# Sharing the first multiplies of the down-weight mixes between the Scalar engine and GpSimd, with one progress semaphore per `mix_tmp` slot

A Trainium2 kernel in raw Bass, reviewed for correctness before it was run.

## The reference

~~~python
import numpy as np
import jax
import jax.numpy as jnp
def _softmax(x, axis=-1):
    return jax.nn.softmax(x, axis=axis)
def _gelu(x):
    return jax.nn.gelu(x, approximate=True)
def _silu(x):
    return jax.nn.silu(x)
def _sigmoid(x):
    return jax.nn.sigmoid(x)
def _layernorm(x, axis=-1, eps=1e-05):
    m = jnp.mean(x, axis=axis, keepdims=True)
    v = jnp.var(x, axis=axis, keepdims=True)
    return (x - m) / jnp.sqrt(v + eps)
def _scatter_add(tgt, idx, src, axis=0):
    return tgt.at[idx].add(src)
def _segment_sum(src, seg, n):
    return jax.ops.segment_sum(src, seg, n)
kernel_name = 'mk_xattn_ffn_d1_seqx_r4_b2c291'
def setup_inputs(seed: int=0):
    np.random.seed(seed)
    _w = jnp.asarray
    def _rec_inputs():
        import jax
        import jax.numpy as jnp
        _rk = jax.random.key(seed)
        x = -0.0002928 + 1 * jax.random.normal(jax.random.fold_in(_rk, 1), (32, 128, 256), jnp.float32)
        _lenS = 128 - jax.random.randint(jax.random.fold_in(_rk, 7), (32,), 0, max(1, 128 // 4) + 1, jnp.int32)
        _lenS2 = 128 - jax.random.randint(jax.random.fold_in(_rk, 8), (32,), 0, max(1, 128 // 4) + 1, jnp.int32)
        _ctx_1024P = jax.random.normal(jax.random.fold_in(_rk, 11), (32, 16, 256), jnp.float32)
        _ctx_1024c = jax.random.dirichlet(jax.random.fold_in(_rk, 511), 0.3 * jnp.ones((16,), jnp.float32), (32, 128))
        _ctx_1024t = jnp.einsum('bsk,bkd->bsd', _ctx_1024c, _ctx_1024P)
        _ctx_1024t = _ctx_1024t * jax.lax.rsqrt(jnp.mean(jnp.square(_ctx_1024t)) + 1e-12) * 0.953939
        ctx_1024 = 4.13588e-05 + 0.999923 * (_ctx_1024t + 0.3 * jax.random.normal(jax.random.fold_in(_rk, 611), (32, 128, 256), jnp.float32))
        itok_BxS_8_8191 = jax.random.randint(jax.random.fold_in(_rk, 12), (32, 128), 8, 2048, jnp.int32)
        itok_BxS2_1_8191 = jax.random.randint(jax.random.fold_in(_rk, 13), (32, 128), 1, 2048, jnp.int32)
        _validS = jnp.arange(128)[None, :] < _lenS[:, None]
        _validS2 = jnp.arange(128)[None, :] < _lenS2[:, None]
        _causal = jnp.tril(jnp.ones((128, 128), dtype=bool))
        mask_BxSxS2_if1 = jnp.where(jnp.ones((32, 128, 128), dtype=bool), 1, 0).astype(jnp.int32)
        return (x, ctx_1024, itok_BxS_8_8191, itok_BxS2_1_8191, mask_BxSxS2_if1)
    x, ctx_1024, itok_BxS_8_8191, itok_BxS2_1_8191, mask_BxSxS2_if1 = _rec_inputs()
    def _L0_xattn_setup():
        import jax, jax.numpy as jnp
        import numpy as np
        DIM = 256
        NUM_HEADS = 16
        HEAD_DIM = DIM // NUM_HEADS
        def _slopes(num_heads):
            ratio = 2.0 ** (-8.0 / num_heads)
            return jnp.asarray([ratio ** i for i in range(1, num_heads + 1)], dtype=jnp.float32)
        key = jax.random.key(seed)
        ks = jax.random.split(key, 10)
        b, q_len, k_len = (2, 512, 1024)
        query = jax.random.normal(ks[0], (b, q_len, DIM), dtype=jnp.float32)
        keys = jax.random.normal(ks[1], (b, k_len, DIM), dtype=jnp.float32)
        values = jax.random.normal(ks[2], (b, k_len, DIM), dtype=jnp.float32)
        query_pos = jnp.sort(jax.random.randint(ks[3], (b, q_len), 0, 2048), axis=-1)
        key_pos = jnp.sort(jax.random.randint(ks[4], (b, k_len), 0, 2048), axis=-1)
        mask = jnp.ones((b, q_len, k_len), dtype=jnp.int32)
        lim = float(np.sqrt(6.0 / (DIM + DIM)))
        W_q = jax.random.uniform(ks[5], (DIM, DIM), minval=-lim, maxval=lim, dtype=jnp.float32)
        W_k = jax.random.uniform(ks[6], (DIM, DIM), minval=-lim, maxval=lim, dtype=jnp.float32)
        W_v = jax.random.uniform(ks[7], (DIM, DIM), minval=-lim, maxval=lim, dtype=jnp.float32)
        W_o = jax.random.uniform(ks[8], (DIM, DIM), minval=-lim, maxval=lim, dtype=jnp.float32)
        return {'query': query, 'keys': keys, 'values': values, 'W_q': W_q, 'W_k': W_k, 'W_v': W_v, 'W_o': W_o, 'query_pos': query_pos, 'key_pos': key_pos, 'mask': mask}
    _L0_xattn_all = _L0_xattn_setup()
    _L0_xattn_in = {k: v for k, v in _L0_xattn_all.items() if k in ('W_q', 'W_k', 'W_v', 'W_o')}
    del _L0_xattn_all
    def _L0_ffn_setup():
        import jax, jax.numpy as jnp
        import numpy as np
        D_MODEL = 256
        EXPANSION = 4
        D_HIDDEN = D_MODEL * EXPANSION
        NUM_STAGES = int(np.log2(D_HIDDEN))
        def butterfly(y, weights, dim):
            lead = y.shape[:-1]
            for stage in range(weights.shape[0]):
                s = 2 ** stage
                nb = dim // (2 * s)
                yr = y.reshape(*lead, nb, 2, s)
                a = yr[..., 0, :]
                b = yr[..., 1, :]
                w = weights[stage].reshape(nb, s, 2, 2)
                na = w[..., 0, 0] * a + w[..., 0, 1] * b
                nb2 = w[..., 1, 0] * a + w[..., 1, 1] * b
                y = jnp.stack([na, nb2], axis=-2).reshape(*lead, dim)
            return y
        key = jax.random.key(seed)
        ks = jax.random.split(key, 6)
        B, S = (4, 512)
        x = jax.random.normal(ks[0], (B, S, D_MODEL), jnp.float32)
        W_exp = jax.random.normal(ks[1], (D_MODEL, D_HIDDEN), jnp.float32) * 0.02
        b_exp = jnp.zeros((D_HIDDEN,), jnp.float32)
        up_weights = jax.random.normal(ks[2], (NUM_STAGES, D_HIDDEN // 2, 2, 2), jnp.float32) * 0.02
        up_bias = jnp.zeros((D_HIDDEN,), jnp.float32)
        down_weights = jax.random.normal(ks[3], (NUM_STAGES, D_HIDDEN // 2, 2, 2), jnp.float32) * 0.02
        W_con = jax.random.normal(ks[4], (D_HIDDEN, D_MODEL), jnp.float32) * 0.02
        b_con = jnp.zeros((D_MODEL,), jnp.float32)
        down_bias = jnp.zeros((D_MODEL,), jnp.float32)
        return dict(x=x, W_exp=W_exp, b_exp=b_exp, up_weights=up_weights, up_bias=up_bias, down_weights=down_weights, W_con=W_con, b_con=b_con, down_bias=down_bias)
    _L0_ffn_all = _L0_ffn_setup()
    _L0_ffn_in = {k: v for k, v in _L0_ffn_all.items() if k in ('W_exp', 'b_exp', 'up_weights', 'up_bias', 'down_weights', 'W_con', 'b_con', 'down_bias')}
    del _L0_ffn_all
    return {'x': x, 'ctx_1024': ctx_1024, 'itok_BxS_8_8191': itok_BxS_8_8191, 'itok_BxS2_1_8191': itok_BxS2_1_8191, 'mask_BxSxS2_if1': mask_BxSxS2_if1, 'L0_xattn_W_q': _L0_xattn_in['W_q'], 'L0_xattn_W_k': _L0_xattn_in['W_k'], 'L0_xattn_W_v': _L0_xattn_in['W_v'], 'L0_xattn_W_o': _L0_xattn_in['W_o'], 'L0_ffn_W_exp': _L0_ffn_in['W_exp'], 'L0_ffn_b_exp': _L0_ffn_in['b_exp'], 'L0_ffn_up_weights': _L0_ffn_in['up_weights'], 'L0_ffn_up_bias': _L0_ffn_in['up_bias'], 'L0_ffn_down_weights': _L0_ffn_in['down_weights'], 'L0_ffn_W_con': _L0_ffn_in['W_con'], 'L0_ffn_b_con': _L0_ffn_in['b_con'], 'L0_ffn_down_bias': _L0_ffn_in['down_bias']}
def reference(x, ctx_1024, itok_BxS_8_8191, itok_BxS2_1_8191, mask_BxSxS2_if1, L0_xattn_W_q, L0_xattn_W_k, L0_xattn_W_v, L0_xattn_W_o, L0_ffn_W_exp, L0_ffn_b_exp, L0_ffn_up_weights, L0_ffn_up_bias, L0_ffn_down_weights, L0_ffn_W_con, L0_ffn_b_con, L0_ffn_down_bias):
    import jax
    import jax.numpy as jnp
    def _L0_xattn_ref(query, keys, values, W_q, W_k, W_v, W_o, query_pos, key_pos, mask):
        import jax, jax.numpy as jnp
        import numpy as np
        DIM = 256
        NUM_HEADS = 16
        HEAD_DIM = DIM // NUM_HEADS
        def _slopes(num_heads):
            ratio = 2.0 ** (-8.0 / num_heads)
            return jnp.asarray([ratio ** i for i in range(1, num_heads + 1)], dtype=jnp.float32)
        b, q_len, _ = query.shape
        k_len = keys.shape[1]
        scale = 1.0 / np.sqrt(HEAD_DIM)
        Q = (query @ W_q.T).reshape(b, q_len, NUM_HEADS, HEAD_DIM).transpose(0, 2, 1, 3)
        K = (keys @ W_k.T).reshape(b, k_len, NUM_HEADS, HEAD_DIM).transpose(0, 2, 1, 3)
        V = (values @ W_v.T).reshape(b, k_len, NUM_HEADS, HEAD_DIM).transpose(0, 2, 1, 3)
        scores = jnp.einsum('bhqd,bhkd->bhqk', Q, K) * scale
        dist = (query_pos[:, :, None] - key_pos[:, None, :]).astype(scores.dtype)
        bias = -_slopes(NUM_HEADS)[None, :, None, None] * dist[:, None, :, :]
        scores = scores + bias
        scores = jnp.where(mask[:, None, :, :] == 0, -jnp.inf, scores)
        m = jnp.max(scores, axis=-1, keepdims=True)
        e = jnp.exp(scores - m)
        attn = e / (1.0 + jnp.sum(e, axis=-1, keepdims=True))
        out = jnp.einsum('bhqk,bhkd->bhqd', attn, V)
        out = out.transpose(0, 2, 1, 3).reshape(b, q_len, DIM)
        return out @ W_o.T
    def _L0_ffn_ref(x, W_exp, b_exp, up_weights, up_bias, down_weights, W_con, b_con, down_bias):
        import jax, jax.numpy as jnp
        import numpy as np
        D_MODEL = 256
        EXPANSION = 4
        D_HIDDEN = D_MODEL * EXPANSION
        NUM_STAGES = int(np.log2(D_HIDDEN))
        def butterfly(y, weights, dim):
            lead = y.shape[:-1]
            for stage in range(weights.shape[0]):
                s = 2 ** stage
                nb = dim // (2 * s)
                yr = y.reshape(*lead, nb, 2, s)
                a = yr[..., 0, :]
                b = yr[..., 1, :]
                w = weights[stage].reshape(nb, s, 2, 2)
                na = w[..., 0, 0] * a + w[..., 0, 1] * b
                nb2 = w[..., 1, 0] * a + w[..., 1, 1] * b
                y = jnp.stack([na, nb2], axis=-2).reshape(*lead, dim)
            return y
        h = jnp.einsum('bsd,dh->bsh', x, W_exp) + b_exp
        h = butterfly(h, up_weights, D_HIDDEN)
        h = jax.nn.gelu(h + up_bias, approximate=False)
        h = butterfly(h, down_weights, D_HIDDEN)
        y = jnp.einsum('bsh,hd->bsd', h, W_con) + b_con
        return y + down_bias
    x = x + _L0_xattn_ref(_layernorm(x, axis=-1), ctx_1024, ctx_1024, L0_xattn_W_q, L0_xattn_W_k, L0_xattn_W_v, L0_xattn_W_o, itok_BxS_8_8191, itok_BxS2_1_8191, mask_BxSxS2_if1)
    x = x + _L0_ffn_ref(_layernorm(x, axis=-1), L0_ffn_W_exp, L0_ffn_b_exp, L0_ffn_up_weights, L0_ffn_up_bias, L0_ffn_down_weights, L0_ffn_W_con, L0_ffn_b_con, L0_ffn_down_bias)
    return x
_drawn_inputs = setup_inputs
def setup_inputs(seed=0):
    import zlib
    import numpy as np
    out = dict(_drawn_inputs(seed))
    spreads = {'L0_ffn_b_exp': (0.0, 0.1),
     'L0_ffn_up_bias': (0.0, 0.1),
     'L0_ffn_b_con': (0.0, 0.1),
     'L0_ffn_down_bias': (0.0, 0.1)}
    factors = {}
    for name, (base, spread) in spreads.items():
        noise = np.random.default_rng([zlib.crc32(name.encode()), seed]).standard_normal(out[name].shape)
        drawn = base * np.exp(spread * noise) if base else spread * noise
        out[name] = jnp.asarray(drawn.astype(out[name].dtype))
    for name, factor in factors.items():
        out[name] = (out[name] * factor).astype(out[name].dtype)
    return out
~~~

## The kernel before

This version passed the check below.

Parts that the change does not touch are left out, as marked.

~~~python
from collections import namedtuple
from functools import partial
from contextlib import ExitStack
import concourse.bass as bass
from concourse import mybir
ALU = mybir.AluOpType
ACT = mybir.ActivationFunctionType
AX_X = mybir.AxisListType.X
F32 = mybir.dt.float32
F32R = mybir.dt.float32r
BF16 = mybir.dt.bfloat16
I32 = mybir.dt.int32
P = 128
BATCHES = 32
DM = 256
KD = DM // P
HEADS, HD = 16, 16
HID = 1024
HC = HID // P
GB = 4
G = BATCHES // GB
GT = GB * P
BLOCK_STAGES = 7
MIX_STAGES = 3
PARTS = 3
HH = 8
VW = 32
EPS = 1e-5
MASKED = -(2.0 ** 100)
SCORE_ROWS = 6 * HD + 2 * PARTS
SCORE_ROWS_M = SCORE_ROWS + PARTS
HID_BUFS = 4
LAG = 2
MIX_TMP = 2
STACK_DMAS = 8
FACTOR_AT = [HC * (2 ** (k + 1) - 2) for k in range(BLOCK_STAGES)]
FACTOR_N = HC * (2 ** (BLOCK_STAGES + 1) - 2)
MIX_UP = [(k, blk * 2 * s + sub, blk * 2 * s + sub + s, blk * s + sub)
          for k, s in enumerate((1, 2, 4)) for blk in range(HC // (2 * s)) for sub in range(s)]
MIX_DOWN = [x for k in (2, 1, 0) for x in MIX_UP if x[0] == k]
def build(nc, x, ctx_t, masks, pos, slopes, w_attn, w_exp_t, w_con, up_bias, out_bias,
          up_factors, down_factors, up_mix, down_mix, ones, out):
    part_scr = nc.dram_tensor("part_scr", (2, 2, PARTS, DM, GT), BF16).ap()
    pos_scr = nc.dram_tensor("pos_scr", (2, PARTS, P, GT), BF16).ap()
    max_scr = nc.dram_tensor("max_scr", (GB, PARTS * HEADS, P), BF16).ap()
    with ExitStack() as stack:
        def sb(name, shape, dt=F32):
            return stack.enter_context(nc.sbuf_tensor(name, shape, dt))
        def sem(name):
            return stack.enter_context(nc.semaphore(name))
        def region(name, *lives):
            tensors, size = [], 0
            for n, life in enumerate(lives):
                words = 0
                with ExitStack() as at_start:
                    for m, (shape, dt) in enumerate(life):
                        tensors.append(at_start.enter_context(nc.sbuf_tensor(f"{name}_{n}_{m}", [P, *shape], dt)))
                        count = 1
                        for d in shape:
                            count *= d
                        words += count // 2 if dt == BF16 else count
                size = max(size, words)
            sb(name, [P, size])
            return tensors
        ident = sb("ident", [P, P])
        ident_bf = sb("ident_bf", [P, P], BF16)
# ... lines 67 to 95 left out
        values_1 = sb("values1", [P, GB, HEADS, VW])
        mix_tmp = sb("mix_tmp", [P, MIX_TMP, DM + 1])
        tokens = ((KD, GT), F32R)
        weight = ((KD, DM), F32R)
# ... lines 100 to 118 left out
        q_stack, k_stack, values = [q_stack_0, q_stack_1], [k_stack_0, k_stack_1], [values_0, values_1]
        psum = stack.enter_context(nc.psum_tensor("psum", [P, 8, 512], F32))
        wa_in = [sem(f"wa_in{w}") for w in range(4)]
        pos_in = sem("pos_in")
        all_masks_in, squares_done, least_found, rows_found, masked_full, masked_ready = (
            sem(n) for n in ("all_masks_in", "squares_done", "least_found", "rows_found", "masked_full", "masked_ready"))
        small_in = sem("small_in")
        wc_in = sem("wc_in")
        wet_in = sem("wet_in")
        factors_in = sem("factors_in")
        waits_passed = sem("waits_passed")
        x_in = [sem(f"x_in{r}") for r in range(2)]
        ctx_in = sem("ctx_in")
        mask_in = sem("mask_in")
        ident_ready = sem("ident_ready")
        ones_ready = sem("ones_ready")
        ones_in = [sem(f"ones_in{r}") for r in range(2)]
        w_high = sem("w_high")
        w_split = sem("w_split")
        pos_val, pos_hi, pos_rest, pos_mid, pos_split = (sem(f"pos_{n}") for n in ("val", "hi", "rest", "mid", "split"))
        pos_stored = sem("pos_stored")
        grow = sem("grow")
        pre_full = sem("pre_full")
        pre_free = sem("pre_free")
        mix_first = sem("mix_first")
        mix_out = sem("mix_out")
        made_full = sem("made_full")
        made_high = sem("made_high")
        made_free = sem("made_free")
        bias_ready = sem("bias_ready")
        stats_done, var_done, eps_done, rstd_done, xn_done = (
            sem(f"{n}_done") for n in ("stats", "var", "eps", "rstd", "xn"))
        bank_full = [[sem(f"bank_full{s}{c}") for c in range(2)] for s in range(2)]
        bank_free = [[sem(f"bank_free{s}{c}") for c in range(2)] for s in range(2)]
        pair_full = [sem(f"pair_full{c}") for c in range(2)]
        pair_free = [sem(f"pair_free{c}") for c in range(2)]
        turn_full = sem("turn_full")
        turn_free = sem("turn_free")
        pv_full = sem("pv_full")
        pv_free = sem("pv_free")
        x_high, a_high, ctx_high = (
            sem(n) for n in ("x_high", "a_high", "ctx_high"))
        ctx_split = [sem(f"ctx_split{c}") for c in range(2)]
        part1_done, part2_done, parts_done = (
            sem(n) for n in ("part1_done", "part2_done", "parts_done"))
        parts_stored = [sem(f"{side}_parts_stored") for side in ("q", "k")]
        mask_ready = sem("mask_ready")
        stack_in = [[sem(f"stack_in{r}{half}") for half in range(2)] for r in range(2)]
        m_over, m_zero, m_safe, m_hi, m_rest, m_mid, m_split = (
# ... lines 168 to 183 left out
        FIRST_STEP, LOOP_STEP, LOOP_TURNS, LAST_STEP = -2, 1, 2, G
        BUTTERFLIES = {G - 2: "down mixes", G - 1: "up mixes", G: "products"}
        def stages(step):
            return [g if 0 <= g < G else None for g in (step, step - 1, step + 2, step + 1)]
        SCORE_T = [("exp", 1, 2 * GB), ("max", 0, 0), ("turn_x", 2, 1), ("query", 2, 1)]
        SCORE = [("max", 0, 2 * GB), ("value", 3, 1), ("output", 1, 1)]
        PAIR = [("key", 3, 1), ("attn", 1, 1)]
        def counts(uses):
            table, done = {}, 0
            for step in range(FIRST_STEP, LAST_STEP + 1):
                for name, stage, number in uses:
                    g = stages(step)[stage]
                    if g is not None:
                        table[name, g] = done
                        done += GB if (name, g) == ("max", 0) else number
            return table
        slot_table = [counts(SCORE_T), counts(SCORE)]
        pair_table = counts(PAIR)
        turn_table, turned = {}, 0
        for step in range(FIRST_STEP, LAST_STEP + 1):
            here = [(n, g) for n, g in zip(("rows", "heads"), stages(step)) if g is not None]
            for n, g in here:
                turn_table[n, g] = (turned + (len(here) == 2 and n == "rows"), len(here))
            turned += GB * len(here)
        def at(table, name, g):
            value = table[name, g.start]
            if isinstance(g.turn, int) and g.turn == 0 and isinstance(g.n, int):
                return value
            by = table[name, g.start + 2] - value
            return value + by * g.turn
        def turn_at(name, g, b):
            first, by = turn_table[name, g.start]
            if isinstance(g.n, int):
                return first + by * b
            return first + by * b + 2 * GB * 2 * g.turn
        def wait(eng, s, value):
            if not (isinstance(value, int) and value <= 0):
# ... lines 221 to 227 left out
        def groups(first, turn=0):
            return [None if g is None else Group(g + 2 * turn, g, turn) for g in stages(first)]
        def opening(step):
            for j in range(FIRST_STEP, 0):
                step(None, *groups(j))
        def pipeline(eng, step, begin=0):
            for j in range(begin, LOOP_STEP):
                step(None, *groups(j))
            with eng.Fori(0, LOOP_TURNS) as turn:
                step(None, *groups(LOOP_STEP, turn))
                step(None, *groups(LOOP_STEP + 1, turn))
            for j in range(LOOP_STEP + 2 * LOOP_TURNS, LAST_STEP + 1):
                step(BUTTERFLIES.get(j), *groups(j))
# ... lines 241 to 251 left out
        def norm_apply(dve, g, n, batches=range(GB)):
# ... lines 253 to 255 left out
            for b in batches:
                last = nc.vector.tensor_scalar(xn[:, b, :], xg[:, b, :], mean_var[:, b, 0:1], rstd[:, b:b + 1],
                                               ALU.subtract, ALU.mult)
                if b == GB - 1:
                    last.then_inc(xn_done, 1)
        def norm_rstd(pool, n):
            wait_apart(pool, var_done, n + 1)
            nc.gpsimd.tensor_scalar(var_eps[:, :], mean_var[:, :, 1], EPS, None, ALU.add).then_inc(eps_done, 1)
            wait_apart(pool, eps_done, n + 1)
            nc.gpsimd.tensor_tensor(rstd[:, :], var_eps[:, :], neg_half[:, :], ALU.pow).then_inc(rstd_done, 1)
        T = [psum[:, c, :] for c in range(2)]
        def turn_ffn_tokens(pe, g):
# ... lines 268 to 277 left out
        def split_ffn_tokens(dve, g):
            for c in range(2):
                dve.wait_ge(t_high, 2 * g + c + 1)
                nc.vector.tensor_tensor(xl[:, c, :], T[c], xh[:, c, :].bitcast(F32), ALU.subtract)\
                    .then_inc(t_free[c], 1)
        def mixes():
            for d, (bufs, plan) in ((1, ([mix_spare[:, :, 0:DM], down_a], MIX_DOWN)), (0, ([mix_spare, wet], MIX_UP))):
                for n, (k, a, b, pair) in enumerate(plan):
                    src, dst = bufs[n // 4 % 2], bufs[1 - n // 4 % 2]
                    w = mixw[d][:, k, pair, :]
                    wa0, wb0, wa1, wb1 = (0, 1, 2, 3) if d == 0 else (0, 2, 1, 3)
                    yield src, dst, a, b, a, w[:, wa0:wa0 + 1], w[:, wb0:wb0 + 1]
                    yield src, dst, a, b, b, w[:, wa1:wa1 + 1], w[:, wb1:wb1 + 1]
        PRODUCT_TURNS = (0, 1, 3, 4, 6)
        all_mixes = list(enumerate(mixes()))
        N_MIX = len(all_mixes) // 2
        STAGE_MIX = N_MIX // MIX_STAGES
        DOWN_MIX_TURNS = (0, 0, 0, 0, 4, 9, 14, 19, 24)
        def mix_turn(butterfly, i):
            if butterfly == "down mixes":
                return all_mixes[DOWN_MIX_TURNS[i]:DOWN_MIX_TURNS[i + 1]]
            if butterfly == "up mixes":
                return all_mixes[N_MIX + 3 * i:N_MIX + 3 * (i + 1)]
            return []
        def mix_source_ready(eng, n):
            if n == 0:
                eng.wait_ge(small_in, 48)
                eng.wait_ge(wc_in, 16)
                eng.wait_ge(parts_done, 4 * G)
            elif n == N_MIX:
                eng.wait_ge(pre_free, HC // 2)
            elif n % STAGE_MIX == 0:
                eng.wait_ge(mix_out, n)
        last_block = (BLOCK_STAGES - 1) % 2
        SLOT = [psum[:, 0:2, :], psum[:, 2:4, :]]
        PV, TURN = psum[:, 4, :], psum[:, 5, :]
        PAIR_BANK = [psum[:, 6, :], psum[:, 7, :]]
        HALF_TOKENS = [slice(0, GT // 2), slice(GT // 2, GT)]
        flat = "p a b -> p (a b)"
        made_pieces = [(w1h[:, k, :], w1l[:, k, :]) for k in range(KD)]
        made_pieces += [(blocks[1 - last_block].rearrange(flat), None)]
        made_pieces += [tuple(w[:, c:c + HC // 2, :].rearrange(flat) for w in (w2h, w2l)) for c in (0, HC // 2)]
        def use(s, name, g):
            return at(slot_table[s], name, g)
        def max_use(g, i):
            return (i % 2, use(i % 2, "max", g) + i // 2) if g.start == 0 else (1, use(1, "max", g) + i)
        def bank_is_full(eng, s, name, g, c):
            eng.wait_ge(bank_full[s][c], use(s, name, g) + 1)
        def round_of(g):
            return g.start // 2 + g.turn
        with nc.Block() as block:
            @block.sync
            def _(sp):
# ... lines 331 to 349 left out
                def load_stacks(g, attend, half):
                    r = g.start % 2
                    if half == 0:
# ... lines 353 to 357 left out
                        for side in range(2):
                            wait_apart(sp, parts_stored[side], 32 * (g.n + 1))
                    if attend is not None:
                        wait_apart(sp, bank_full[0][1], use(0, "exp", attend) + GB * (half + 1))
                    tok = HALF_TOKENS[half]
                    for side, st, pieces in ((0, q_stack[r], [(0, 0, 3), (3, 0, 2), (5, 0, 1)]),
                                             (1, k_stack[r], [(0, 0, 3), (3, 1, 2), (5, 2, 1)])):
                        scr = part_scr[r, side].rearrange("a (i h) n -> (a i) h n", h=HEADS)
                        for row, part, n in pieces:
                            if side == 0 or n == 1:
                                src = scr[HD * part:HD * (part + n), :, tok]
                            else:
                                src = scr[None, HD * part:HD * (part + 1), :, tok].to_broadcast([n, HD, HEADS, GT // 2])
                            sp.dma_start(st[HD * row:HD * (row + n), :, tok], src).then_inc(stack_in[r][half], 16)
                        row = 6 * HD + (PARTS if side == 0 else 0)
                        sp.dma_start(st[row:row + PARTS, :, tok], pos_scr[side][:, bass.ds(HEADS * g.n, HEADS), tok])\
                            .then_inc(stack_in[r][half], 16)
                def step(butterfly, maxima, attend, project, value):
                    if attend:
                        store_max(attend, GB - 1)
                    def with_max(store=None, load=None):
                        if maxima and store is not None:
                            store_max(maxima, store)
                        if maxima and load is not None:
                            load_max(maxima, load)
                    if project and project.start + 1 < G:
# ... lines 384 to 435 left out
                sp.dma_start(posi[:], pos).then_inc(pos_in, 16)
                for t, src in ((slope, slopes), (outb, out_bias)):
                    sp.dma_start(t[:], src).then_inc(pos_in, 16)
                sp.dma_start(all_masks.rearrange("p (g b n) -> p g (b n)", g=G, n=P),
                             masks[:, :, 0].rearrange("g p b n -> p g (b n)")).then_inc(all_masks_in, 16)
                for t, src in ((mixw[0], up_mix), (mixw[1], down_mix), (upb, up_bias)):
                    sp.dma_start(t[:], src).then_inc(small_in, 16)
                load_ones(0)
                opening(step)
# ... lines 445 to 449 left out
                for b in range(GB):
                    sp.wait_ge(max_in[b], 16 * G)
            @block.gpsimd
            def _(pool):
                nc.gpsimd.memset(neg_half[:, :], -0.5).then_inc(ident_ready, 1)
                nc.gpsimd.memset(ident[:, :], 0.0).then_inc(ident_ready, 1)
                pool.wait_ge(ident_ready, 2)
                nc.gpsimd.affine_select(out=ident[:, :], in_=ident[:, :], compare_op=ALU.not_equal, fill=1.0,
                                        base=0, pattern=[[-1, P]], channel_multiplier=1).then_inc(ident_ready, 1)
                pool.wait_ge(ident_ready, 3)
                nc.gpsimd.tensor_copy(ident_bf[:, :], ident[:, :]).then_inc(ident_ready, 1)
                def third_parts(g, pieces):
                    for n in pieces:
                        wait_apart(pool, part2_done, 4 * g.n + n + 1)
                        nc.gpsimd.tensor_tensor(parts[:, n, 2], rest[:, n % 2], parts[:, n, 1], ALU.subtract)\
                            .then_inc(parts_done, 1)
                def split_max(g, b):
                    n = 4 * g.n + b + 1
                    nm, t = neg_max[:, b, :], m_tmp[:, b]
                    wait_apart(pool, bank_free[1][1], max_use(g, 2 * b + 1)[1] + 1)
                    nc.gpsimd.tensor_scalar(t[:, 0], nm, 2.0 ** 40, None, ALU.mult).then_inc(m_over, 1)
                    wait_apart(pool, m_over, n)
                    nc.gpsimd.tensor_scalar(t[:, 1], t[:, 0], 0.0, None, ALU.mult).then_inc(m_zero, 1)
                    wait_apart(pool, m_zero, n)
                    nc.gpsimd.tensor_tensor(t[:, 2], nm, t[:, 1], ALU.add).then_inc(m_safe, 1)
                    wait_apart(pool, m_safe, n)
                    nc.gpsimd.tensor_copy(m_parts[:, b, 0], t[:, 2]).then_inc(m_hi, 1)
                    wait_apart(pool, m_hi, n)
                    nc.gpsimd.tensor_tensor(t[:, 3], t[:, 2], m_parts[:, b, 0], ALU.subtract).then_inc(m_rest, 1)
                    wait_apart(pool, m_rest, n)
                    nc.gpsimd.tensor_copy(m_parts[:, b, 1], t[:, 3]).then_inc(m_mid, 1)
                    wait_apart(pool, m_mid, n)
                    nc.gpsimd.tensor_tensor(m_parts[:, b, 2], t[:, 3], m_parts[:, b, 1], ALU.subtract)\
                        .then_inc(m_split, 1)
                def step(butterfly, maxima, attend, project, value):
                    if project and not maxima:
                        norm_rstd(pool, project.n)
                    for b in range(GB):
                        if maxima:
                            split_max(maxima, b)
                        if value and b == 0:
                            third_parts(value, (2,))
                        if project and maxima and b == 0:
                            norm_rstd(pool, project.n)
                        if value and b == 0:
                            third_parts(value, (3,))
                    if butterfly == "products":
                        norm_rstd(pool, G)
                    if project and project.start == 0:
                        for r in range(2):
                            nc.gpsimd.memset(values[r][:], 1.0).then_inc(ones_ready, 1)
                    if project:
                        wait_apart(pool, ctx_high, 2 * project.n + 1)
                        nc.gpsimd.tensor_tensor(cl[:, 0], ctx_raw[:, 0], ch[:, 0].bitcast(F32), ALU.subtract)\
                            .then_inc(ctx_split[0], 1)
                        third_parts(project, (0, 1))
                opening(step)
                pipeline(pool, step)
            @block.scalar
            def _(act):
                def exp(g, i):
                    for q in range(2):
                        act.wait_ge(bank_full[0][q], use(0, "exp", g) + i + 1)
                        if i >= 2 and q == 0:
                            act.wait_ge(pv_full, 8 * g.n + i - 1)
                        nc.scalar.activation(exps[i % 2][:, 4 * q:4 * q + 4, :].rearrange("p h n -> p (h n)"),
                                             SLOT[0][:, q, :], ACT.Exp).then_inc(bank_free[0][q], 1)
                def take_heads(g, b):
                    act.wait_ge(pv_full, 8 * g.n + 2 * b + 2)
                    if b >= 2:
                        act.wait_ge(turn_full, turn_at("heads", g, b - 2) + 1)
# ... lines 521 to 530 left out
                def first_part(g, n):
# ... lines 532 to 535 left out
                    else:
                        act.wait_ge(pair_full[n - 2], at(pair_table, "key", g) + 1)
                    src = SLOT[0][:, n, :] if n < 2 else PAIR_BANK[n - 2]
                    nc.scalar.activation(parts[:, n, 0], src, ACT.Copy,
                                         scale=HD ** -0.5 if n < 2 else 1.0).then_inc(part1_done, 1)
                def second_part(g, n):
                    if n < 2:
# ... lines 543 to 547 left out
                def take_blocks(n):
                    if n == 0:
                        act.wait_ge(mix_out, N_MIX)
                    act.wait_ge(pre_full, n + 1)
                    nc.scalar.activation(mix_spare[:, 2 * n:2 * n + 2, :], SLOT[0][:, :, 0:DM + 1], ACT.Copy)\
                        .then_inc(pre_free, 1)
                def take_product(n):
                    act.wait_ge(made_full, n + 1)
                    nc.scalar.activation(made_pieces[n][0], SLOT[1].rearrange("p a n -> p (a n)"), ACT.Copy)\
                        .then_inc(made_high, 1)
                for w in range(4):
                    act.wait_ge(wa_in[w], 16)
                    nc.scalar.activation(w_high_part[w][:], wa[:, w], ACT.Copy).then_inc(w_high, 1)
                def step(butterfly, maxima, attend, project, value):
                    if project and project.start == 1:
                        act.wait_ge(all_masks_in, 16)
                        nc.scalar.activation(mask_squares, all_masks, ACT.Square).then_inc(squares_done, 1)
                    for i in range(2 * GB):
                        if attend:
                            exp(attend, i)
                        if attend and i == 0:
                            take_rows(attend, GB - 1)
                        if attend and i >= 2 and i % 2 == 0:
                            take_heads(attend, i // 2 - 1)
                        if value and i < 2:
                            first_part(value, 2 + i)
                        if value and 2 <= i < 4:
                            second_part(value, i)
                        if maxima and i in (4, 6):
                            take_rows(maxima, i // 2 - 2)
                        for n, (src, dst, a, b, o, wfirst, wsecond) in mix_turn(butterfly, i):
                            mix_source_ready(act, n)
                            if n >= MIX_TMP:
                                act.wait_ge(mix_out, n - MIX_TMP + 1)
                            nc.scalar.activation(mix_tmp[:, n % MIX_TMP, 0:src.shape[2]], src[:, a, :], ACT.Copy,
                                                 scale=wfirst).then_inc(mix_first, 1)
                        if butterfly == "products" and i in PRODUCT_TURNS:
                            take_product(PRODUCT_TURNS.index(i))
                    if attend:
                        take_heads(attend, GB - 1)
                    if project:
                        for c in range(2):
                            bank_is_full(act, 0, "turn_x", project, c)
                            nc.scalar.activation(xh[:, c, :], SLOT[0][:, c, :], ACT.Copy).then_inc(x_high, 1)
                    if maxima:
                        take_rows(maxima, 2)
                    if value:
                        if value.start < 2:
                            act.wait_ge(ones_ready, 2)
                        take_values(value, 0)
                    if butterfly == "down mixes":
                        take_blocks(0)
                    if value:
                        take_values(value, 1)
                    if butterfly == "down mixes":
                        take_blocks(1)
                    if attend:
                        for c in range(2):
                            act.wait_ge(pair_full[c], at(pair_table, "attn", attend) + 1)
                            nc.scalar.activation(ah[:, c, :], PAIR_BANK[c], ACT.Copy).then_inc(a_high, 1)
# ... lines 608 to 624 left out
            def _(dve):
# ... lines 626 to 634 left out
                def normalise(g, b):
                    n = 4 * g.n + b + 1
                    dve.wait_ge(turn_full, turn_at("heads", g, b) + 1)
                    nc.vector.tensor_scalar(den[:, b % 2], turned[:, :, HD], 1.0, None, ALU.add)\
                        .then_inc(den_done, 1)
                    dve.wait_ge(den_done, n)
                    nc.vector.reciprocal(recip[:, b % 2], den[:, b % 2]).then_inc(recip_done, 1)
                    dve.wait_ge(recip_done, n)
                    nc.vector.tensor_tensor(attn[:, b].rearrange("p (h d) -> p h d", d=HD), turned[:, :, 0:HD],
                                            recip[:, b % 2][:, :, None].to_broadcast([P, HEADS, HD]),
                                            ALU.mult).then_inc(turn_free, 1)
                def make_rest(g, n):
                    dve.wait_ge(part1_done, 4 * g.n + n + 1)
                    wait(dve, parts_done, 4 * g.n + n - 1)
                    src = SLOT[0][:, n, :] if n < 2 else PAIR_BANK[n - 2]
                    nc.vector.scalar_tensor_tensor(rest[:, n % 2], src, HD ** -0.5 if n < 2 else 1.0,
                                                   parts[:, n, 0], ALU.mult, ALU.subtract)\
                        .then_inc((*bank_free[0], *pair_free)[n], 1)
                def grow_blocks(d, k):
# ... lines 654 to 664 left out
                    fac = factors[:, FACTOR_AT[k]:FACTOR_AT[k] + 2 * HC * n].rearrange("p (c o j) -> p c o j", c=HC, o=2)
                    dst = blocks[k % 2].rearrange("p c j -> p (c j)")[:, 0:2 * HC * n].rearrange(
                        "p (c o j) -> p c o j", c=HC, o=2)
                    nc.vector.tensor_tensor(dst, prev[:, :, None, :].to_broadcast([P, HC, 2, n]), fac, ALU.mult)\
                        .then_inc(grow, 1)
                def split_product_low(n):
# ... lines 671 to 678 left out
                def split_positions():
                    dve.wait_ge(pos_in, 48)
                    for side in range(2):
                        nc.vector.tensor_scalar(posf[:, side], posi[:, side], slope[:, side:side + 1], None,
                                                ALU.mult).then_inc(pos_val, 1)
                    dve.wait_ge(pos_val, 2)
                    nc.vector.tensor_copy(posp[:, :, 0], posf[:]).then_inc(pos_hi, 1)
# ... lines 686 to 692 left out
                def step(butterfly, maxima, attend, project, value):
                    if project:
                        dve.wait_ge(x_in[project.start % 2], 16 * (round_of(project) + 1))
                    for i in range(2 * GB):
                        if maxima:
                            reduce_max(maxima, i)
                        if project and not maxima and i == 1:
                            norm_apply(dve, project.n, project.n)
                        if value and i in (1, 2):
                            make_rest(value, i + 1)
                        if attend and i >= 3 and i % 2:
                            normalise(attend, (i - 3) // 2)
                        if project and maxima and i < 2:
                            norm_stats(project.n, range(2 * i, 2 * i + 2))
                        if project and i == (2 if maxima else 0):
                            if not maxima:
                                norm_stats(project.n, range(GB))
                            norm_measure(dve, project.n)
                            if project.start == 0:
                                split_weight(0)
                        if project and maxima and i in (4, 5):
                            norm_apply(dve, project.n, project.n, range(2 * i - 8, 2 * i - 6))
                        for n, (src, dst, a, b, o, wfirst, wsecond) in mix_turn(butterfly, i):
                            mix_source_ready(dve, n)
                            dve.wait_ge(mix_first, n + 1)
                            nc.vector.scalar_tensor_tensor(dst[:, o, :], src[:, b, :], wsecond,
                                                           mix_tmp[:, n % MIX_TMP, 0:src.shape[2]], ALU.mult,
                                                           ALU.add).then_inc(mix_out, 1)
                        if butterfly == "down mixes":
                            for k in {6: (1, 2, 3), 7: (4, 5)}.get(i, ()):
                                grow_blocks(0, k)
                        if butterfly == "products" and i == 0:
                            dve.wait_ge(mix_out, 2 * N_MIX)
                            nc.vector.tensor_tensor(hid_bias[:], wet[:, :, DM], upb[:], ALU.add).then_inc(bias_ready, 1)
                        if butterfly == "products" and i - 1 in PRODUCT_TURNS and i != 4:
                            split_product_low(PRODUCT_TURNS.index(i - 1))
                        if butterfly == "products" and i == 2:
                            norm_stats(0, range(GB))
                            norm_measure(dve, G)
                        if butterfly == "products" and i == 6:
                            norm_apply(dve, 0, G)
                    if butterfly == "down mixes":
                        grow_blocks(0, BLOCK_STAGES - 1)
                    if project:
                        if project.start == 0:
                            split_weight(1)
                        for c in range(2):
                            dve.wait_ge(x_high, 2 * project.n + c + 1)
                            nc.vector.tensor_tensor(xl[:, c, :], SLOT[0][:, c, :], xh[:, c, :].bitcast(F32),
# ... lines 742 to 763 left out
                    if value:
                        dve.wait_ge(mask_in, 16 * (value.n + 1))
                        nc.vector.tensor_scalar(mask_add[value.start % 2][:], mask_raw[:], 0.0, MASKED,
                                                ALU.is_equal, ALU.mult).then_inc(mask_ready, 1)
                    if project:
                        for n in range(2):
# ... lines 770 to 779 left out
                dve.wait_ge(least_found, 1)
                nc.vector.tensor_scalar(row_masked[:], row_least[:], 0.0, None, ALU.is_equal).then_inc(rows_found, 1)
                dve.wait_ge(masked_full, 1)
                nc.vector.tensor_scalar(masked[:], TURN[:, 0:GB], -2.0, None, ALU.mult).then_inc(masked_ready, 1)
                pipeline(dve, step)
            @block.tensor
            def _(pe):
                pe.wait_ge(ident_ready, 4)
                def score_half(slot, count, r, i, rows, transposed, with_masks):
# ... lines 789 to 791 left out
                    for q in range(2):
                        wait(pe, bank_free[slot][q], count)
                        dst = SLOT[slot][:, q, :]
                        if with_masks:
                            nc.tensor.matmul(dst.rearrange("p (h n) -> p h n", n=P), ident_bf[:, :],
                                             mask_add[r][:, int(transposed), b:b + 1, :].to_broadcast([P, 4, P]),
                                             start=True, stop=False, skip_group_check=True)
# ... lines 799 to 838 left out
                def turn_others(maxima, attend, i):
                    if maxima and i in (4, 6, 8):
                        turn_max(maxima, i // 2 - 2)
                    if attend and i in (4, 6, 8, 10):
                        turn_attn(attend, i // 2 - 2)
                def split_product(dst, pairs, first_in_bank):
                    terms = [(l, r_) for (lh, ll), (rh, rl) in pairs for l, r_ in ((lh, rh), (ll, rh), (lh, rl))]
                    for i, (l, r_) in enumerate(terms):
# ... lines 847 to 849 left out
                def tokens_product(name, g, c, a_h, a_l, w):
# ... lines 851 to 858 left out
                    last.then_inc(bank_full[1][c], 1)
                def projection(dst, m, w, a_h, a_l):
                    cols = slice(m * P, (m + 1) * P)
                    return split_product(dst, [((w_high_part[w][:, k, cols], w_low_part[w][:, k, cols]), (a_h[:, k, :], a_l[:, k, :]))
# ... lines 863 to 882 left out
                def make_product(g, n):
                    if n == 0:
                        pe.wait_ge(bank_free[1][1], use(1, "output", g))
                        pe.wait_ge(mix_out, 2 * N_MIX)
                    elif n == 3:
                        pe.wait_ge(made_high, 3)
# ... lines 889 to 986 left out
        HB = [psum[:, i, :] for i in (2, 3, 6, 7)]
        Y = [psum[:, 4 + c, :] for c in range(2)]
        with nc.Block() as block:
# ... lines 990 to 995 left out
            @block.gpsimd
            def _(pool):
                def residual(g):
                    wait_apart(pool, stored, 16 * g)
                    nc.gpsimd.tensor_tensor(x_res[:], x_all[:, bass.ds(GB * g, GB), :],
                                            bias_sum[:, None, :].to_broadcast([P, GB, DM]), ALU.add)\
# ... lines 1002 to 1098 left out
def kernel(x, ctx_1024, itok_BxS_8_8191, itok_BxS2_1_8191, mask_BxSxS2_if1, L0_xattn_W_q, L0_xattn_W_k,
# ... lines 1100 to 1115 left out
    arrays = {
# ... lines 1117 to 1120 left out
        "slopes": np.tile(np.stack([-slope, slope], 1), (G, 1)),
# ... lines 1122 to 1134 left out
    args = [nc.dram_tensor(f"in_{n}", a.shape, mybir.dt.from_np(a.dtype), kind="ExternalInput").ap()
            for n, a in arrays.items()]
    args.append(nc.dram_tensor("out_x", (BATCHES, P, DM), F32, kind="ExternalOutput").ap())
# ... lines 1138 to 1141 left out
~~~

## The change

Each down or up mix scales one block row into a `mix_tmp` slot, and the Vector engine then adds the second scaled row. The change moves the odd-numbered multiplies of the down mixes from the Scalar engine to GpSimd, so the two slots are filled by two engines in parallel and the Scalar engine has more time for exponentials. `mix_first` becomes a pair of semaphores, one per slot, so that the Vector engine waits for the right producer of each row.

~~~diff
--- before.py
+++ after.py
@@ -139,9 +139,9 @@
         pos_stored = sem("pos_stored")
         grow = sem("grow")
         pre_full = sem("pre_full")
         pre_free = sem("pre_free")
-        mix_first = sem("mix_first")
+        mix_first = [sem(f"mix_first{r}") for r in range(2)]
         mix_out = sem("mix_out")
         made_full = sem("made_full")
         made_high = sem("made_high")
         made_free = sem("made_free")
@@ -298,8 +298,10 @@
                 return all_mixes[DOWN_MIX_TURNS[i]:DOWN_MIX_TURNS[i + 1]]
             if butterfly == "up mixes":
                 return all_mixes[N_MIX + 3 * i:N_MIX + 3 * (i + 1)]
             return []
+        def pool_multiplies(n):
+            return n % 2 == 1 and n < N_MIX
         def mix_source_ready(eng, n):
             if n == 0:
                 eng.wait_ge(small_in, 48)
                 eng.wait_ge(wc_in, 16)
@@ -492,8 +494,15 @@
                         if project and maxima and b == 0:
                             norm_rstd(pool, project.n)
                         if value and b == 0:
                             third_parts(value, (3,))
+                        for n, (src, dst, a, b2, o, wfirst, wsecond) in mix_turn(butterfly, 2 * b) + mix_turn(butterfly, 2 * b + 1):
+                            if pool_multiplies(n):
+                                mix_source_ready(pool, n)
+                                if n >= MIX_TMP:
+                                    pool.wait_ge(mix_out, n - MIX_TMP + 1)
+                                nc.gpsimd.tensor_scalar(mix_tmp[:, n % MIX_TMP, 0:src.shape[2]], src[:, a, :], wfirst,
+                                                        None, ALU.mult).then_inc(mix_first[n % MIX_TMP], 1)
                     if butterfly == "products":
                         norm_rstd(pool, G)
                     if project and project.start == 0:
                         for r in range(2):
@@ -575,13 +584,15 @@
                             second_part(value, i)
                         if maxima and i in (4, 6):
                             take_rows(maxima, i // 2 - 2)
                         for n, (src, dst, a, b, o, wfirst, wsecond) in mix_turn(butterfly, i):
+                            if pool_multiplies(n):
+                                continue
                             mix_source_ready(act, n)
                             if n >= MIX_TMP:
                                 act.wait_ge(mix_out, n - MIX_TMP + 1)
                             nc.scalar.activation(mix_tmp[:, n % MIX_TMP, 0:src.shape[2]], src[:, a, :], ACT.Copy,
-                                                 scale=wfirst).then_inc(mix_first, 1)
+                                                 scale=wfirst).then_inc(mix_first[n % MIX_TMP], 1)
                         if butterfly == "products" and i in PRODUCT_TURNS:
                             take_product(PRODUCT_TURNS.index(i))
                     if attend:
                         take_heads(attend, GB - 1)
@@ -713,9 +724,9 @@
                         if project and maxima and i in (4, 5):
                             norm_apply(dve, project.n, project.n, range(2 * i - 8, 2 * i - 6))
                         for n, (src, dst, a, b, o, wfirst, wsecond) in mix_turn(butterfly, i):
                             mix_source_ready(dve, n)
-                            dve.wait_ge(mix_first, n + 1)
+                            dve.wait_ge(mix_first[n % MIX_TMP], n // MIX_TMP + 1)
                             nc.vector.scalar_tensor_tensor(dst[:, o, :], src[:, b, :], wsecond,
                                                            mix_tmp[:, n % MIX_TMP, 0:src.shape[2]], ALU.mult,
                                                            ALU.add).then_inc(mix_out, 1)
                         if butterfly == "down mixes":
~~~

## The check

The check is the build for the chip, then a run in the instruction-level simulator with its race detector on. The run must end, and the outputs must be finite and agree with the reference within bounds. The ways it can end:

A. it passes
B. a data race: two accesses to the same memory (SBUF, PSUM or DRAM) that nothing orders, a PSUM bank conflict among them
C. a semaphore race: a wait that different increments can meet, or an increment or clear that is not ordered with a wait and can change what the wait sees
D. deadlock or hang: instructions wait on each other for ever, whether the build finds the cycle, the simulator stops, or the run times out
E. NaN or inf turns up in an output or on the way
F. wrong values: finite, but they differ from the reference by more than the check allows
G. a read of memory that was never written or still holds another tile's data, or an access out of bounds
H. the build refuses the kernel: no space, an operand or instruction that the hardware rules do not allow, or a check of the builder such as low-precision accumulation
I. the chip stops the program with an error

## The review, before the run

Numbers first. `MIX_UP` has 12 entries and each yields two mixes, so `N_MIX` is 24 and `STAGE_MIX` is 8. "down mixes" runs at step 6 with maxima 6, attend 5, value 7 and no project. `DOWN_MIX_TURNS` gives mixes 0–3 at i=3, 4–8 at i=4, 9–13 at i=5, 14–18 at i=6 and 19–23 at i=7. Pool takes 1 and 3 at b=1, 5–13 odd at b=2, and 15–23 odd at b=3.

**Source readiness on Pool (least trusted).**
- `mix_source_ready` waits on `small_in`, `wc_in` and `parts_done` only for `n == 0`. Pool takes only odd n, so all its branches are empty there.
- Mix 1 also skips `if n >= MIX_TMP`. Its `tensor_scalar` reads `mix_spare[:, 0, 0:DM]`, which is guarded by `wc_in`, and a column of `mixw[1]`, which a DMA counted by `small_in` wrote. Pool waits for neither.
- Before the change this was safe, because ACT ran mix 1 after its own mix 0 waits.
- No visible transitive path closes it. Pool's last cross-engine wait is `split_max(6, 1)` on `bank_free[1][1]`, met by DVE's `reduce_max` at i=3. DVE reaches its own `small_in` and `wc_in` waits after that reduction.
- `part2_done` 32 comes from `second_part(value, 3)`, which ACT runs before mix 0.
- The Trainium skill's DMA page says only the full completion count proves that data landed. Pool never observes it here for `wc_in`, so that DMA's writes and the Pool read are unordered.
- Mix 3 onward is covered: `mix_out >= 2` follows DVE's own source waits.

**Progress between Pool and DVE.**
- At i=4 DVE runs `reduce_max(6, 4)`, then mixes 4–8. Mix 5 waits for `mix_first[1] >= 3`, and Pool has given 2, from mixes 1 and 3.
- Pool's mix 5 sits in b=2, behind `split_max(maxima, 2)`. That waits on `bank_free[1][1]` for `max_use(g, 5)[1] + 1`, that is use+6.
- DVE has freed use+5 and would free the sixth only at i=5, after mix 5. Value and output uses of the slot come later still.
- This is a cycle: DVE waits for Pool and Pool waits for DVE. Any run that gets past mix 1 stops here.

**Checked and sound.**
- `mix_tmp` reuse: both producers wait for `mix_out >= n - 1`, so DVE has consumed mix n-2.
- Stage edges on Pool: mix 9 waits for `mix_out` 8 and mix 17 for 16, so the missing `n % STAGE_MIX` wait is covered there.
- Overwriting a source: DVE's mix 8 writes `mix_spare` after it consumed Pool's mix 7. Mix 16 on `down_a` is alike.
- `mix_first` counts: slot 1 gets 12 increments from Pool. ACT continues at mix 25, after `mix_out >= 24`, so the two incrementers are ordered. Waits of `n // MIX_TMP + 1` match.
- ACT's even mixes keep their waits. Up mixes stay wholly on ACT.
- `b2` avoids clobbering Pool's loop variable `b`.
- No Pool operand is in PSUM. The per-partition scalar multiply is fp32 and writes the same width DVE reads, so numerics should not move.

**Which comes first.** Pool issues mix 1 at b=1, before the cycle can close at b=2. A detector that checks each access should stop at the unordered read of `mix_spare`. If an omitted line orders that load, or races are reported only after the run, the hang is what shows. Stale or unwritten `mix_spare` is a smaller possibility.

A 2%, B 55%, C 2%, D 36%, E 1%, F 1%, G 2%, H 1%, I 0%.

Forecast: B

## The result

The version failed with a data race.

~~~text
RaceCondition: Single-core race (core 0)
READ(project_mem_1_0) without proper synchronization with prior op WRITE(project_mem_1_0) that updates wc_in to 16, but this READ only waited on wc_in >= 0. The prior op is SDMA packets on HWDGE queue of SP (qSPDynamicHW) engines 0,1,2,3,4,5,6,7,8,9,10,11,12,13,14,15 (#231 on engine 0).
Prior Instruction I-514 :  SP DMACopy wait:S[bank_full01]>=60 out=[dt.float32@project_mem_1_0_set:[[2056, 128], [257, 8], [1, 256]]] in=[dt.float32@in_w_con_set:[[256, 1024], [1, 1], [1, 256]]] queue=qSPDynamicHW mode=Copy oob_is_err=True cce_op=AluOpType.bypass single_packet=False ant_dge_precooked=False  update:S[wc_in]+=16
Current Instruction I-1083 :  PL TensorScalarPtr out=[dt.float32@mix_tmp_set+257:[[514, 128], [1, 256]]] in=[dt.float32@project_mem_1_0_set:[[2056, 128], [1, 256]], dt.float32@mixw1_set+33:[[48, 128], [1, 1]]] op0=AluOpType.mult reverse0=False op1=AluOpType.bypass reverse1=False apply_transpose=False is_tensor_scalar_addr=False is_scalar_tensor_tensor=False is_tensor_tensor_scan=False negate_second_output=False  update:S[mix_first1]++1
~~~

## The repair

A later version passed the same check. Against the failing version:

~~~diff
--- before.py
+++ after.py
@@ -477,37 +477,40 @@
                     wait_apart(pool, m_safe, n)
                     nc.gpsimd.tensor_copy(m_parts[:, b, 0], t[:, 2]).then_inc(m_hi, 1)
                     wait_apart(pool, m_hi, n)
                     nc.gpsimd.tensor_tensor(t[:, 3], t[:, 2], m_parts[:, b, 0], ALU.subtract).then_inc(m_rest, 1)
                     wait_apart(pool, m_rest, n)
                     nc.gpsimd.tensor_copy(m_parts[:, b, 1], t[:, 3]).then_inc(m_mid, 1)
                     wait_apart(pool, m_mid, n)
                     nc.gpsimd.tensor_tensor(m_parts[:, b, 2], t[:, 3], m_parts[:, b, 1], ALU.subtract)\
                         .then_inc(m_split, 1)
+                def first_products(butterfly, i):
+                    for n, (src, _, a, _, _, wfirst, _) in mix_turn(butterfly, i):
+                        if pool_multiplies(n):
+                            mix_source_ready(pool, n - 1)
+                            if n >= MIX_TMP:
+                                pool.wait_ge(mix_out, n - MIX_TMP + 1)
+                            nc.gpsimd.tensor_scalar(mix_tmp[:, n % MIX_TMP, 0:src.shape[2]], src[:, a, :], wfirst,
+                                                    None, ALU.mult).then_inc(mix_first[n % MIX_TMP], 1)
                 def step(butterfly, maxima, attend, project, value):
                     if project and not maxima:
                         norm_rstd(pool, project.n)
                     for b in range(GB):
+                        first_products(butterfly, 2 * b)
                         if maxima:
                             split_max(maxima, b)
                         if value and b == 0:
                             third_parts(value, (2,))
                         if project and maxima and b == 0:
                             norm_rstd(pool, project.n)
                         if value and b == 0:
                             third_parts(value, (3,))
-                        for n, (src, dst, a, b2, o, wfirst, wsecond) in mix_turn(butterfly, 2 * b) + mix_turn(butterfly, 2 * b + 1):
-                            if pool_multiplies(n):
-                                mix_source_ready(pool, n)
-                                if n >= MIX_TMP:
-                                    pool.wait_ge(mix_out, n - MIX_TMP + 1)
-                                nc.gpsimd.tensor_scalar(mix_tmp[:, n % MIX_TMP, 0:src.shape[2]], src[:, a, :], wfirst,
-                                                        None, ALU.mult).then_inc(mix_first[n % MIX_TMP], 1)
+                        first_products(butterfly, 2 * b + 1)
                     if butterfly == "products":
                         norm_rstd(pool, G)
                     if project and project.start == 0:
                         for r in range(2):
                             nc.gpsimd.memset(values[r][:], 1.0).then_inc(ones_ready, 1)
                     if project:
                         wait_apart(pool, ctx_high, 2 * project.n + 1)
                         nc.gpsimd.tensor_tensor(cl[:, 0], ctx_raw[:, 0], ch[:, 0].bitcast(F32), ALU.subtract)\
                             .then_inc(ctx_split[0], 1)
~~~

## Which parts matter

Each of these was run through the same check:

- only the part of the repair at lines 486 to 486 (from `def step(butterfly, maxima, attend, project, value):`) of the failing version: failed with a data race, as before
- the repair without its part at lines 490 to 490 (from `if maxima:`) of the failing version: deadlocked ("DeadlockException: Deadlock detected! / simulate(): machine quiescent with 47 timeline(s) still parked — deadlock: /   core 0 I-1090: parked on SemWait { wait: SyncWait { sync_type: semaphore, id: 154, ant_name: Some("bank_free11"), wait_mode: sem_ge_imm, wait_value: Some(62), wait_reg: None }, receive_overhead_ns: 35 }")
- the repair without its part at lines 498 to 504 (from `for n, (src, dst, a, b2, o, wfirst, wsecond) in mix_turn(butterfly, 2 `) of the failing version: failed with a data race, as before

## Why

**The fault.** In the failing version Pool issues its first mix with

`mix_source_ready(pool, n)`

For that mix n is 1. The helper waits on `small_in`, `wc_in` and `parts_done` only under `if n == 0:`. Its other branches need n equal to `N_MIX` (24) or a multiple of `STAGE_MIX` (8). `pool_multiplies` admits only odd n, so every branch is empty on Pool. Mix 1 also skips `if n >= MIX_TMP:`. Before the change one engine, ACT, ran mix 0 and then mix 1, so mix 1 inherited the waits.

**The message.** The reading instruction counts out as mix 1. Its output `mix_tmp_set+257` is slot 1. The first `MIX_DOWN` entry is stage 2, pair 0, so its weights start at 32, and `wa1` is column 1, giving `mixw1_set+33`. The source starts at row 0 of `project_mem_1_0`, the tensor that the SP copy of `in_w_con` fills and that signals `wc_in`. Pool had observed `wc_in >= 0`, so nothing ordered the read after that DMA.

No other route closes the gap. Pool's last wait on another engine before that read, in `split_max(6, 1)`, is for `bank_free[1][1]` at 60. DVE supplies that at i = 3 before its own `wc_in` wait.

**What repairs the race.** In `first_products`, `mix_source_ready(pool, n - 1)` makes mix 1 wait for `small_in` 48, `wc_in` 16 and `parts_done` 32. This is a real ordering, so it cures the race. Pool made the 32 `parts_done` increments earlier in its own stream, so that wait cannot block it for ever. For mixes 9 and 17 the call adds only `mix_out` 8 and 16, which `n - MIX_TMP + 1` already demanded.

The runs agree. Defining the helper alone still races, because nothing calls it. Keeping the old loop at lines 498 to 504 still races. The run without the part at line 490 keeps the new wait and reaches a deadlock instead of the race.

**The second fault, hidden behind the first.** In the old order Pool runs `split_max(maxima, 2)` and only then the mixes of turn 4.
- `slot_table[1]["max", 6]` is 56, so that `split_max` waits for `bank_free[1][1]` at 56 + 5 + 1 = 62.
- DVE at i = 4 runs `reduce_max(6, 4)`, then mix 5, which needs `mix_first[1]` at 3. Its next maximum comes at i = 5.
- Pool has supplied 2, from mixes 1 and 3. Its next increment stands behind the wait for 62.

So Pool waits for DVE's i = 5 reduction, and DVE waits at i = 4 for Pool.

The repair's `first_products(butterfly, 2 * b)` ahead of `split_max` puts mixes 5 and 7 before that wait. The run without it parked on `bank_free11` at 62, as counted. That run drops mixes 5 and 7 rather than moving them late. Up to `split_max(6, 2)`, though, Pool does the same mixes as in the old order, since turns 0 and 2 have none.

Moving the loop body into a helper matters only as a means of calling it twice.

**Not settled.** The deadlock message does not print the engine of I-1090. Its number is close to the Pool instruction of the failing run. Whether `mixw[1]` would have been reported too is not shown. The old order with only the `n - 1` wait was not run.

## On a chip

It can do harm: Pool may read `mix_spare` before the `in_w_con` DMA has landed and scale stale bytes, with nothing in the code to signal it. In this version the hang at turn 4 would come before such values reached an output; with that order mended they could give wrong results. This rests on the code and on the Trainium skill's DMA page, which says that only the full completion count shows the data has landed; whether the timing on a chip would lose the race is not shown. The wait cycle at turn 4 would hang a chip by the same order of the code, though what was seen is a closely related hang, in the simulator, with a part of the repair left out.

## The review in hindsight

The review was right in letter and in place. The deciding step was to evaluate the helper for the indices the new engine really gets: "Pool takes only odd n, so all its branches are empty there." It then checked that mix 1 skips the `MIX_TMP` wait and that no earlier Pool wait carries `wc_in`, because `split_max(6, 1)` is met before DVE's own source waits. The report names that instruction, buffer and semaphore.

It also found the second fault from the counts: `use+6` is 62, the value in the deadlock of the partial run. It placed the two in order correctly, with mix 1 at b = 1 and the cycle at b = 2, and chose the race on the expectation that the detector checks each access as it comes. No real flaw shows. Its doubt about omitted lines was fair, since `reduce_max` is not printed.

## What to carry to other kernels

When every second item of a sequence moves to another engine, evaluate each conditional wait for the indices that engine receives: waits placed on the first item or on stage edges may all fall on the other engine. The new engine should itself wait for the semaphore of each DMA whose data it reads, or wait for an increment that another engine makes after its own such wait. Then set the moved work against the waits already in that engine's stream, turn by turn with real counts, because a race reported first can hide a deadlock a few instructions later.
